# Moving the attention-output transposes from the projection bank into the two transpose banks, with new places for the output product, the projections and the residual add

A Trainium2 kernel in raw Bass, reviewed for correctness before it was run.

## The reference

~~~python
import numpy as np
import jax
import jax.numpy as jnp
def _softmax(x, axis=-1):
    return jax.nn.softmax(x, axis=axis)
def _gelu(x):
    return jax.nn.gelu(x, approximate=True)
def _silu(x):
    return jax.nn.silu(x)
def _sigmoid(x):
    return jax.nn.sigmoid(x)
def _layernorm(x, axis=-1, eps=1e-05):
    m = jnp.mean(x, axis=axis, keepdims=True)
    v = jnp.var(x, axis=axis, keepdims=True)
    return (x - m) / jnp.sqrt(v + eps)
def _scatter_add(tgt, idx, src, axis=0):
    return tgt.at[idx].add(src)
def _segment_sum(src, seg, n):
    return jax.ops.segment_sum(src, seg, n)
kernel_name = 'mk_seq_preln_d1_jaxref_r8_9b32d2'
def setup_inputs(seed: int=0):
    np.random.seed(seed)
    _w = jnp.asarray
    def _L0_attn_setup():
        import jax, jax.numpy as jnp
        import numpy as np
        B, S, E = (2, 256, 256)
        H, KVH, D = (32, 8, 64)
        ROPE_THETA = 10000.0
        def apply_rope(t, pos):
            d = t.shape[-1]
            half = d // 2
            inv_freq = 1.0 / ROPE_THETA ** (jnp.arange(half, dtype=jnp.float32) / half)
            ang = pos[:, None].astype(jnp.float32) * inv_freq[None, :]
            cos = jnp.cos(ang)[None, None]
            sin = jnp.sin(ang)[None, None]
            t1, t2 = (t[..., :half], t[..., half:])
            return jnp.concatenate([t1 * cos - t2 * sin, t1 * sin + t2 * cos], axis=-1).astype(t.dtype)
        key = jax.random.key(seed)
        ks = jax.random.split(key, 5)
        sc = 1.0 / np.sqrt(E)
        return {'x': jax.random.normal(ks[0], (B, S, E), jnp.float32), 'Wq': jax.random.normal(ks[1], (E, H * D), jnp.float32) * sc, 'Wk': jax.random.normal(ks[2], (E, KVH * D), jnp.float32) * sc, 'Wv': jax.random.normal(ks[3], (E, KVH * D), jnp.float32) * sc, 'Wo': jax.random.normal(ks[4], (H * D, E), jnp.float32) * sc}
    _L0_attn_in = _L0_attn_setup()
    def _L0_ffn_setup():
        import jax, jax.numpy as jnp
        import numpy as np
        EPS = 1e-07
        def per_token_quant_int8(x, eps=EPS):
            absmax = jnp.max(jnp.abs(x), axis=-1, keepdims=True)
            scale = jnp.maximum(absmax, eps) / 127.0
            q = jnp.clip(jnp.round(x / scale), -128, 127).astype(jnp.int8)
            return (q, scale)
        key = jax.random.key(seed)
        k1, k2, k3, k4 = jax.random.split(key, 4)
        B, S, IN, OUT = (4, 512, 256, 256)
        x = jax.random.normal(k1, (B, S, IN), dtype=jnp.float32)
        weight = jax.random.randint(k2, (OUT, IN), -127, 128, dtype=jnp.int32).astype(jnp.int8)
        w_scale = jax.random.uniform(k3, (OUT, 1), dtype=jnp.float32) * 0.01 + 0.0001
        bias = jax.random.normal(k4, (OUT,), dtype=jnp.float32)
        return {'x': x, 'weight': weight, 'w_scale': w_scale, 'bias': bias}
    _L0_ffn_in = _L0_ffn_setup()
    _d = {'L0_attn_x': _L0_attn_in['x'], 'L0_attn_Wq': _L0_attn_in['Wq'], 'L0_attn_Wk': _L0_attn_in['Wk'], 'L0_attn_Wv': _L0_attn_in['Wv'], 'L0_attn_Wo': _L0_attn_in['Wo'], 'L0_ffn_weight': _L0_ffn_in['weight'], 'L0_ffn_w_scale': _L0_ffn_in['w_scale'], 'L0_ffn_bias': _L0_ffn_in['bias']}
    _x0 = _d['L0_attn_x']
    _d['L0_attn_x'] = jax.random.normal(jax.random.fold_in(jax.random.key(seed), 1), (4, 512, 256), dtype=_x0.dtype)
    del _x0
    return _d
def reference(L0_attn_x, L0_attn_Wq, L0_attn_Wk, L0_attn_Wv, L0_attn_Wo, L0_ffn_weight, L0_ffn_w_scale, L0_ffn_bias):
    def _L0_attn_ref(x, Wq, Wk, Wv, Wo):
        import jax, jax.numpy as jnp
        import numpy as np
        B, S, E = (2, 256, 256)
        H, KVH, D = (32, 8, 64)
        ROPE_THETA = 10000.0
        def apply_rope(t, pos):
            d = t.shape[-1]
            half = d // 2
            inv_freq = 1.0 / ROPE_THETA ** (jnp.arange(half, dtype=jnp.float32) / half)
            ang = pos[:, None].astype(jnp.float32) * inv_freq[None, :]
            cos = jnp.cos(ang)[None, None]
            sin = jnp.sin(ang)[None, None]
            t1, t2 = (t[..., :half], t[..., half:])
            return jnp.concatenate([t1 * cos - t2 * sin, t1 * sin + t2 * cos], axis=-1).astype(t.dtype)
        b, s, _ = x.shape
        g = H // KVH
        q = (x @ Wq).reshape(b, s, H, D).transpose(0, 2, 1, 3)
        k = (x @ Wk).reshape(b, s, KVH, D).transpose(0, 2, 1, 3)
        v = (x @ Wv).reshape(b, s, KVH, D).transpose(0, 2, 1, 3)
        pos = jnp.arange(s)
        q = apply_rope(q, pos)
        k = apply_rope(k, pos)
        k = jnp.repeat(k, g, axis=1)
        v = jnp.repeat(v, g, axis=1)
        scores = jnp.einsum('bhqd,bhkd->bhqk', q, k) / jnp.sqrt(jnp.float32(D))
        causal = jnp.tril(jnp.ones((s, s), dtype=bool))
        scores = jnp.where(causal[None, None], scores, jnp.finfo(x.dtype).min)
        attn = jax.nn.softmax(scores, axis=-1)
        out = jnp.einsum('bhqk,bhkd->bhqd', attn, v)
        out = out.transpose(0, 2, 1, 3).reshape(b, s, H * D)
        return out @ Wo
    def _L0_ffn_ref(x, weight, w_scale, bias):
        import jax, jax.numpy as jnp
        import numpy as np
        EPS = 1e-07
        def per_token_quant_int8(x, eps=EPS):
            absmax = jnp.max(jnp.abs(x), axis=-1, keepdims=True)
            scale = jnp.maximum(absmax, eps) / 127.0
            q = jnp.clip(jnp.round(x / scale), -128, 127).astype(jnp.int8)
            return (q, scale)
        q, in_scale = per_token_quant_int8(x)
        acc = jnp.einsum('bsk,nk->bsn', q, weight, preferred_element_type=jnp.int32)
        out = acc.astype(jnp.float32) * in_scale * w_scale[:, 0] + bias
        return out.astype(jnp.float16)
    x = L0_attn_x
    x = x + _L0_attn_ref(_layernorm(x, axis=-1), L0_attn_Wq, L0_attn_Wk, L0_attn_Wv, L0_attn_Wo)
    x = x + _L0_ffn_ref(_layernorm(x, axis=-1), L0_ffn_weight, L0_ffn_w_scale, L0_ffn_bias)
    return x
_drawn_inputs = setup_inputs
def setup_inputs(seed=0):
    import zlib
    import numpy as np
    out = dict(_drawn_inputs(seed))
    spreads = {}
    factors = {}
    for name, (base, spread) in spreads.items():
        noise = np.random.default_rng([zlib.crc32(name.encode()), seed]).standard_normal(out[name].shape)
        drawn = base * np.exp(spread * noise) if base else spread * noise
        out[name] = jnp.asarray(drawn.astype(out[name].dtype))
    for name, factor in factors.items():
        out[name] = (out[name] * factor).astype(out[name].dtype)
    return out
~~~

## The kernel before

This version passed the check below.

Parts that the change does not touch are left out, as marked.

~~~python
import numpy as np
import concourse.bass as bass
from concourse import mybir
from contextlib import ExitStack
BATCH, SEQ, EMB = 4, 512, 256
HEADS, KV_HEADS, HEAD_DIM = 32, 8, 64
GROUP_HEADS = HEADS // KV_HEADS
LN_EPS, QUANT_EPS, QUANT_MAX = 1e-5, 1e-7, 127.0
P = 128
TOK_TILES = BATCH * SEQ // P
Q_TILES = SEQ // P
K_TILES = EMB // P
STEPS = BATCH * KV_HEADS
UNITS = Q_TILES * GROUP_HEADS
PROJ_TILES = 3
KEYS = 2
GROUP_COLS = (GROUP_HEADS + 2) * HEAD_DIM
LAG = 3
ATTEND_LAG = 2
PROJECT_AT = {0: 0, 1: 1, 4: 2}
ROTATE_AT = {3: 0, 4: 1, 7: 2}
HIGH_AT = {6: 0, 7: 1, 10: 2}
MASKED = -3.0e38
PROB_SCALE = 2.0 ** 14
VALUE_SCALE = 2.0 ** 10
EXPONENT_BITS = 0x7F800000
LEAST_SUM = 1e-30
ROUND_MAGIC = 1.5 * 2.0 ** 23
HI, LO = 0, 1
WO_STAGES = 6
WO_CHUNKS = HEADS * HEAD_DIM // (2 * P)
LN_STEPS = 5
def attention_ffn_kernel(nc: bass.Bass, x: bass.AP, w_group: bass.AP, w_value: bass.AP, w_out: bass.AP,
                         ffn_weight: bass.AP, ffn_scale: bass.AP, ffn_bias: bass.AP,
                         cos_table: bass.AP, sin_table: bass.AP, out: bass.AP):
    f32, f32r, bf16, f16 = mybir.dt.float32, mybir.dt.float32r, mybir.dt.bfloat16, mybir.dt.float16
    ALU, ACT, AX = mybir.AluOpType, mybir.ActivationFunctionType, mybir.AxisListType
# ... lines 38 to 40 left out
    with ctx:
        def sb(name, shape, dt):
            return ctx.enter_context(nc.sbuf_tensor(name, shape, dt))
        def pb(name):
            return ctx.enter_context(nc.psum_tensor(name, [P, 512], f32))
        def sem(name):
            return ctx.enter_context(nc.semaphore(name))
        ident = sb("ident", [P, P], f32)
        ident_b = sb("ident_b", [P, P], bf16)
        mask = sb("mask", [P, P], bf16)
# ... lines 51 to 54 left out
        sin = sb("sin", [P, SEQ], f32)
        resid = sb("resid", [P, TOK_TILES, EMB], f32)
        xT = sb("xT", [P, 2, K_TILES, TOK_TILES * P], f32r)
        value = sb("value", [P, 2, TOK_TILES, KV_HEADS * HEAD_DIM], f16)
        wo = sb("wo", [P, 2, HEADS * HEAD_DIM // P, EMB], f32r)
        wv = sb("wv", [P, 2, K_TILES, KV_HEADS * HEAD_DIM], f32r)
        wg_raw = [sb(f"wg_raw{n}", [P, K_TILES, GROUP_COLS], f32) for n in range(2)]
        wg = [sb(f"wg{n}", [P, 2, K_TILES, GROUP_COLS], f32r) for n in range(2)]
        vg = [sb(f"vg{n}", [P, 2, Q_TILES, HEAD_DIM], f16) for n in range(2)]
        qT = [sb(f"qT{n}", [P, GROUP_HEADS, SEQ], f32r) for n in range(2)]
        kT = [sb(f"kT{n}", [P, 2, SEQ], f32r) for n in range(2)]
# ... lines 66 to 106 left out
        vg_loaded = [sem(f"vg_loaded{n}") for n in range(2)]
        wv_hi, wv_lo, wo_hi, wo_lo = sem("wv_hi"), sem("wv_lo"), sem("wo_hi"), sem("wo_lo")
        wg_hi, wg_lo = sem("wg_hi"), sem("wg_lo")
        stats_done, aggr_done, ln_step, root_done = sem("stats_done"), sem("aggr_done"), sem("ln_step"), sem("root_done")
        xn_ready, xn_turned, xT_hi, xT_lo = sem("xn_ready"), sem("xn_turned"), sem("xT_hi"), sem("xT_lo")
        v_done, v_hi, v_lo = sem("v_done"), sem("v_hi"), sem("v_lo")
        wv_step, wv_summed, pow_spread, pow_kept = sem("wv_step"), sem("wv_summed"), sem("pow_spread"), sem("pow_kept")
        proj_done, raw_kept = sem("proj_done"), sem("raw_kept")
        swapped = [sem(f"swapped{n}") for n in range(PROJ_TILES)]
        rope_first, rope_second, rope_done, hi_kept, lo_kept = sem("rope_first"), sem("rope_second"), sem("rope_done"), sem("hi_kept"), sem("lo_kept")
        q_placed = [sem(f"q_placed{n}") for n in range(2)]
        scores_done, max_done, exp_done = sem("scores_done"), sem("max_done"), sem("exp_done")
        turned, probT_hi, probT_lo, pv_done = sem("turned"), sem("probT_hi"), sem("probT_lo"), sem("pv_done")
        inv_done, o_normed, o_turned = sem("inv_done"), sem("o_normed"), sem("o_turned")
        oT_hi, oT_lo, wo_done, resid_added = sem("oT_hi"), sem("oT_lo"), sem("wo_done"), sem("resid_added")
        fw_cast, fw_turned, fwT_kept = sem("fw_cast"), sem("fw_turned"), sem("fwT_kept")
        amax_done, quant_step, q_ready, q_turned = sem("amax_done"), sem("quant_step"), sem("q_ready"), sem("q_turned")
        qT_kept, ffn_done, ffn_step, out_ready, stored = sem("qT_kept"), sem("ffn_done"), sem("ffn_step"), sem("out_ready"), sem("stored")
        block = ctx.enter_context(nc.Block())
        LAST = STEPS // 2 - 1
        def all_steps(eng, body):
            body(0, 0, True, False)
            body(0, 1, False, False)
            with eng.Fori(1, LAST) as it:
                body(it, 0, False, False)
                body(it, 1, False, False)
            body(LAST, 0, False, False)
            body(LAST, 1, False, True)
        def following(it, par):
            return (it, 1) if par == 0 else (it + 1, 0)
        def tile_no(it, par, j):
            return it * (2 * PROJ_TILES) + (PROJ_TILES * par + j), j, it * 2 + par
        def unit_no(it, par, u):
            return it * (2 * UNITS) + (par * UNITS + u)
        def part_no(it, par, v):
            return it * (2 * Q_TILES) + (par * Q_TILES + v)
        def query_part(it, par, v):
            if v >= 0:
                return it, par, v
            return (it - 1, 1, v + Q_TILES) if par == 0 else (it, 0, v + Q_TILES)
        def query_tile(v):
            return Q_TILES - 1 - v
        @block.sync
        def _(sp):
            for k in range(K_TILES):
                sp.dma_start(raw[k][:, :], w_value[k * P:(k + 1) * P, :]).then_inc(wv_loaded, 16)
            for b in range(BATCH):
                sp.dma_start(resid[:, b * Q_TILES:(b + 1) * Q_TILES, :],
                             x_tiles[:, b * Q_TILES:(b + 1) * Q_TILES, :]).then_inc(x_loaded, 16)
            sp.dma_start(cos[:, :], cos_table).then_inc(tables_loaded, 16)
            sp.dma_start(sin[:, :], sin_table).then_inc(tables_loaded, 16)
            sp.dma_start(fw_raw[:, :, :], ffn_weight.rearrange("(t p) k -> p t k", p=P)).then_inc(ffn_loaded, 16)
            sp.dma_start(fscale[:, :], ffn_scale.rearrange("n o -> o n").partition_broadcast(P)).then_inc(ffn_loaded, 16)
            sp.dma_start(fbias[:, :], ffn_bias.rearrange("(o n) -> o n", o=1).partition_broadcast(P)).then_inc(ffn_loaded, 16)
            for c in range(WO_CHUNKS):
                if c >= WO_STAGES:
                    sp.wait_ge(wo_lo, c - WO_STAGES + 1)
                sp.dma_start(wo_stage[c % WO_STAGES].rearrange("p (t n) -> p t n", n=EMB),
                             w_out[c * 2 * P:(c + 1) * 2 * P, :].rearrange("(t p) n -> p t n", p=P))\
                    .then_inc(wo_loaded[c % WO_STAGES], 16)
            def swap_halves(it, par, j):
                T, ring, _ = tile_no(it, par, j)
                sp.wait_ge(raw_kept, T + 1)
                for q in range(4):
                    o = q ^ 1
                    sp.dma_start(swp[ring][32 * q:32 * q + 32, :], raw[ring][32 * o:32 * o + 32, :])\
                        .then_inc(swapped[ring], 16)
            def place_queries(it, par, j):
                T, _, _ = tile_no(it, par, j)
# ... lines 176 to 186 left out
            projected(0, 0)
            def step(it, par, first, last):
                if not last:
                    projected(*following(it, par))
# ... lines 191 to 196 left out
        def _(pool):
# ... lines 198 to 204 left out
            def load_values(it, par):
# ... lines 206 to 209 left out
                if not (isinstance(it, int) and it == 0):
                    pool.wait_ge(pv_done, unit_no(it, par, -UNITS))
                for a in (HI, LO):
                    nc.gpsimd.dma_start(vg[par][:, a, :, :], value[:, a, bass.ds(b * Q_TILES, Q_TILES),
# ... lines 214 to 217 left out
            nc.gpsimd.memset(ones[:, :], 1.0).then_inc(const_ready, 1)
            nc.gpsimd.memset(ident[:, :], 0.0).then_inc(const_zeroed, 1)
            nc.gpsimd.memset(ident_b[:, :], 0.0).then_inc(const_zeroed, 1)
            nc.gpsimd.memset(mask[:, :], 0.0).then_inc(const_zeroed, 1)
# ... lines 222 to 228 left out
            def split_group_weights(it, par):
# ... lines 230 to 233 left out
                nc.gpsimd.tensor_tensor(wg[par][:, HI, :, :], wg_raw[par][:, :, :],
                                        zero[:, :].unsqueeze(2).broadcast_to([P, K_TILES, GROUP_COLS]),
                                        ALU.add).then_inc(wg_hi, 1)
                pool.wait_ge(wg_hi, t + 1)
                nc.gpsimd.tensor_tensor(wg[par][:, LO, :, :], wg_raw[par][:, :, :],
                                        wg[par][:, HI, :, :].bitcast(f32), ALU.subtract).then_inc(wg_lo, 1)
            for par in range(2):
                split_group_weights(0, par)
            def rotate_second(it, par, j):
                T, ring, use = tile_no(it, par, j)
                pool.wait_ge(swapped[ring], use * 64 + 64)
                nc.gpsimd.tensor_tensor(swp[ring][:, :], swp[ring][:, :], sin[:, :], ALU.mult).then_inc(rope_second, 1)
                pool.wait_ge(rope_second, T + 1)
                pool.wait_ge(rope_first, T + 1)
                nc.gpsimd.tensor_tensor(raw[ring][:, :], raw[ring][:, :], swp[ring][:, :], ALU.add).then_inc(rope_done, 1)
            def keep_low(it, par, j):
                T, ring, _ = tile_no(it, par, j)
                pool.wait_ge(hi_kept, T + 1)
                high, low = (kT[par][:, HI, :], kT[par][:, LO, :]) if j == KEYS else (q_hi[j], q_lo[j])
                nc.gpsimd.tensor_tensor(low, raw[ring][:, :], high.bitcast(f32), ALU.subtract).then_inc(lo_kept, 1)
            def rotate_and_split(it, par):
                rotate_second(it, par, 0)
# ... lines 256 to 262 left out
            load_values(0, 0)
            def step(it, par, first, last):
                more = not (isinstance(it, int) and it == LAST)
                if more:
# ... lines 267 to 274 left out
        def _(pe):
            def turn_xn(t):
# ... lines 277 to 282 left out
                last.then_inc(xn_turned, 1)
            def split_product(out_ap, left, right, n):
                for k in range(n):
                    for a, b in ((HI, HI), (HI, LO), (LO, HI)):
# ... lines 287 to 305 left out
            for g in range(KV_HEADS):
                for a in range(2):
                    last = nc.tensor.matmul(x_bank[HEAD_DIM * a:HEAD_DIM * (a + 1), g:g + 1],
                                            wv_pow[:, g * HEAD_DIM:(g + 1) * HEAD_DIM], ident[:, 0:1],
                                            start=True, stop=True)
            last.then_inc(pow_spread, 1)
# ... lines 312 to 317 left out
            for n in range(K_TILES):
                for k in range(K_TILES):
                    last = nc.tensor.transpose(o_bank[:, :].bitcast(bf16)[:, k * EMB + n * P:k * EMB + (n + 1) * P],
                                               fw_b[:, n, k * P:(k + 1) * P], ident_b[:, :])
            last.then_inc(fw_turned, 1)
            def project(it, par, j):
                b = (it * 2 + par) // KV_HEADS
                cols = slice(j * P, (j + 1) * P)
                if j == 0:
                    pe.wait_ge(wg_lo, it * 2 + (par + 1))
                split_product(x_bank[:, :],
                              lambda a, k: wg[par][:, a, k, cols],
                              lambda c, k: xT[:, c, k, bass.ds(b * SEQ, SEQ)], K_TILES).then_inc(proj_done, 1)
            def scores(it, par, u):
                i, h = query_tile(u // GROUP_HEADS), u % GROUP_HEADS
                U, n = unit_no(it, par, u), (i + 1) * P
                if not (isinstance(U, int) and U < 4):
                    pe.wait_ge(exp_done, U - 3)
                if u == 0:
                    pe.wait_ge(lo_kept, tile_no(it, par, KEYS)[0] + 1)
                if u in (0, 2):
                    pe.wait_ge(q_placed[h // 2], it * 128 + (64 * par + 64))
                bank, q = s_bank[(par * UNITS + u) % 4], qT[par][:, h, i * P:(i + 1) * P]
                nc.tensor.matmul(bank[:, 0:n], q, kT[par][:, HI, 0:n], start=True, stop=False)
                nc.tensor.matmul(bank[:, 0:n], q, kT[par][:, LO, 0:n], start=False, stop=False)
                nc.tensor.matmul(bank[:, i * P:n], ident_b[:, :], mask[:, :], start=False, stop=True)\
                    .then_inc(scores_done, 1)
            def turn(it, par, u):
                i, U, ring = query_tile(u // GROUP_HEADS), unit_no(it, par, u), u % 2
                pe.wait_ge(exp_done, U + 1)
                if not (isinstance(U, int) and U < 2):
                    pe.wait_ge(probT_lo, U - 1)
                for k in range(i + 1):
                    last = nc.tensor.transpose(t_bank[ring][:, k * P:(k + 1) * P],
                                               prob[ring][:, k * P:(k + 1) * P], ident[:, :])
                last.then_inc(turned, 1)
            def attend(it, par, u):
                h, U, ring, i = u % GROUP_HEADS, unit_no(it, par, u), u % 4, query_tile(u // GROUP_HEADS)
                pe.wait_ge(probT_lo, U + 1)
                if u == 0:
                    pe.wait_ge(vg_loaded[par], it * 32 + 32)
                if h == 0 and not (isinstance(U, int) and U == 0):
                    pe.wait_ge(o_normed, part_no(it, par, u // GROUP_HEADS))
                for k in range(i + 1):
                    for a, b in ((HI, HI), (HI, LO), (LO, HI)):
                        last = nc.tensor.matmul(o_bank[:, h * HEAD_DIM:(h + 1) * HEAD_DIM],
                                                probT[ring][:, a, k * P:(k + 1) * P], vg[par][:, b, k, :],
                                                start=(k == 0 and (a, b) == (HI, HI)),
                                                stop=(k == i and (a, b) == (LO, HI)))
                last.then_inc(pv_done, 1)
            def turn_output(it, par, v):
                J = part_no(it, par, v)
                pe.wait_ge(o_normed, J + 1)
                if not (isinstance(J, int) and J == 0):
                    pe.wait_ge(resid_added, J)
                for a in range(2):
                    last = nc.tensor.transpose(x_bank[:, a * P:(a + 1) * P], o_norm[:, a * P:(a + 1) * P], ident[:, :])
                last.then_inc(o_turned, 1)
            def out_product(it, par, v):
                g, J = (it * 2 + par) % KV_HEADS, part_no(it, par, v)
                pe.wait_ge(oT_lo, J + 1)
                split_product(x_bank[:, EMB:2 * EMB],
                              lambda a, k: oT[:, a, k * P:(k + 1) * P],
                              lambda c, k: wo[:, c, g * 2 + k, :], 2).then_inc(wo_done, 1)
            for j in range(PROJ_TILES):
                if j >= 1:
                    pe.wait_ge(raw_kept, j)
                project(0, 0, j)
            pe.wait_ge(xT_lo, TOK_TILES)
            for u in range(LAG):
                scores(0, 0, u)
            def step(it, par, first, last):
                nit, npar = following(it, par)
                T = it * 6 + (3 * par + 3)
                J = part_no(it, par, 0)
                for u in range(UNITS):
                    if u + LAG < UNITS:
                        scores(it, par, u + LAG)
                    elif not last:
                        scores(nit, npar, u + LAG - UNITS)
                    turn(it, par, u)
                    if u >= ATTEND_LAG:
                        attend(it, par, u - ATTEND_LAG)
                    elif not first:
                        attend(it - 1 if par == 0 else it, 1 - par, UNITS + u - ATTEND_LAG)
                    if u in PROJECT_AT and not last:
                        j = PROJECT_AT[u]
                        if j == 1 or first:
                            pe.wait_ge(raw_kept, T + j)
                        else:
                            pe.wait_ge(resid_added, J - 1 if j == 0 else J)
                        project(nit, npar, j)
                    if u % 4 == 2 and not (first and u == 2):
                        if u == 2 and not last:
                            pe.wait_ge(raw_kept, T + 2)
                        if u == 6 and not last:
                            pe.wait_ge(raw_kept, T + 3)
                        turn_output(*query_part(it, par, u // 4 - 1))
                    if u % 4 == 3 and not (first and u == 3):
                        if first and u == 7:
                            pe.wait_ge(wo_lo, WO_CHUNKS)
                        out_product(*query_part(it, par, u // 4 - 1))
            all_steps(pe, step)
            for u in range(UNITS - ATTEND_LAG, UNITS):
                attend(LAST, 1, u)
            turn_output(LAST, 1, Q_TILES - 1)
            out_product(LAST, 1, Q_TILES - 1)
            def turn_quant(t):
                pe.wait_ge(q_ready, t + 1)
                if t >= 2:
                    pe.wait_ge(qT_kept, t - 1)
                for k in range(K_TILES):
                    last = nc.tensor.transpose(t_bank[t % 2][:, :].bitcast(bf16)[:, k * P:(k + 1) * P],
                                               qi[t % 2][:, k * P:(k + 1) * P], ident_b[:, :])
                last.then_inc(q_turned, 1)
            def ffn_product(t):
                pe.wait_ge(qT_kept, t + 1)
                if t >= 4:
                    pe.wait_ge(ffn_step, 3 * (t - 4) + 1)
                for k in range(K_TILES):
                    last = nc.tensor.matmul(s_bank[t % 4][:, 0:EMB], qiT[t % 2][:, k, :], fwT[:, k, :],
                                            start=(k == 0), stop=(k == K_TILES - 1))
                last.then_inc(ffn_done, 1)
# ... lines 441 to 447 left out
        def _(act):
            for k in range(K_TILES):
                act.wait_ge(wv_step, K_TILES + 4 + k)
                nc.scalar.activation(wv[:, HI, k, :], raw[k][:, :], ACT.Copy).then_inc(wv_hi, 1)
            def keep_value(t):
                act.wait_ge(v_done, t + 1)
                nc.scalar.activation(value[:, HI, t, :], t_bank[t % 2][:, :], ACT.Copy).then_inc(v_hi, 1)
            def scale_wo(c):
                if c == 0:
                    act.wait_ge(pow_kept, 1)
                act.wait_ge(wo_loaded[c % WO_STAGES], 16 * (c // WO_STAGES) + 16)
                nc.scalar.activation(wo[:, HI, 2 * c:2 * c + 2, :].rearrange("p t n -> p (t n)"), wo_stage[c % WO_STAGES],
                                     ACT.Copy, scale=pow_rows[:, c:c + 1]).then_inc(wo_hi, 1)
            def root(n):
                act.wait_ge(ln_step, n)
                nc.scalar.activation(root_t[:, :], ve[:, :], ACT.Sqrt).then_inc(root_done, 1)
            root(1)
            for t in range(TOK_TILES):
                act.wait_ge(xn_turned, t + 1)
                nc.scalar.activation(xT[:, HI, :, t * P:(t + 1) * P],
                                     s_bank[t % 4][:, 0:EMB].rearrange("p (k n) -> p k n", k=K_TILES),
                                     ACT.Copy).then_inc(xT_hi, 1)
                if t >= 1:
                    keep_value(t - 1)
# ... lines 472 to 474 left out
            act.wait_ge(fw_turned, 1)
            nc.scalar.activation(fwT[:, :, :].rearrange("p k n -> p (k n)"), o_bank[:, :].bitcast(bf16)[:, 0:2 * EMB],
                                 ACT.Copy).then_inc(fwT_kept, 1)
            def keep_raw(it, par, j):
                T, ring, _ = tile_no(it, par, j)
                act.wait_ge(proj_done, T + 1)
                if not (isinstance(T, int) and T < PROJ_TILES):
                    act.wait_ge(lo_kept, T - 2)
                nc.scalar.activation(raw[ring][:, :], x_bank[:, :], ACT.Copy,
                                     scale=(1.0 if j == KEYS else HEAD_DIM ** -0.5)).then_inc(raw_kept, 1)
            def keep_high(it, par, j):
                T, ring, _ = tile_no(it, par, j)
                act.wait_ge(rope_done, T + 1)
                if not (isinstance(it, int) and it == 0):
                    act.wait_ge(scores_done, unit_no(it, par, -UNITS))
                if j < KEYS and not (isinstance(T, int) and T < PROJ_TILES):
                    act.wait_ge(q_placed[j], it * 128 + 64 * par)
                dst = kT[par][:, HI, :] if j == KEYS else q_hi[j]
                nc.scalar.activation(dst, raw[ring][:, :], ACT.Copy).then_inc(hi_kept, 1)
            def exponentials(it, par, u):
                U, n = unit_no(it, par, u), (query_tile(u // GROUP_HEADS) + 1) * P
                slot = par * UNITS + u
                act.wait_ge(max_done, U + 1)
                if not (isinstance(U, int) and U < 2):
                    act.wait_ge(turned, U - 1)
                nc.scalar.activation(prob[u % 2][:, 0:n], s_bank[slot % 4][:, 0:n], ACT.Exp,
                                     bias=neg_max[:, slot % 4:slot % 4 + 1],
                                     accum_out=row_sum[:, slot:slot + 1]).then_inc(exp_done, 1)
            def keep_probT(it, par, u):
                U, n = unit_no(it, par, u), (query_tile(u // GROUP_HEADS) + 1) * P
                act.wait_ge(turned, U + 1)
                if not (isinstance(U, int) and U < 4):
                    act.wait_ge(pv_done, U - 3)
                nc.scalar.activation(probT[u % 4][:, HI, 0:n], t_bank[u % 2][:, 0:n], ACT.Copy,
                                     scale=PROB_SCALE).then_inc(probT_hi, 1)
            def keep_oT(it, par, v):
                J = part_no(it, par, v)
                act.wait_ge(o_turned, J + 1)
                if not (isinstance(J, int) and J == 0):
                    act.wait_ge(wo_done, J)
                nc.scalar.activation(oT[:, HI, :], x_bank[:, 0:EMB], ACT.Copy).then_inc(oT_hi, 1)
            for j in range(PROJ_TILES):
                keep_raw(0, 0, j)
                if j >= 1:
                    keep_high(0, 0, j - 1)
            keep_high(0, 0, 2)
            act.wait_ge(wo_lo, WO_CHUNKS)
            for u in range(LAG - 1):
                exponentials(0, 0, u)
            def step(it, par, first, last):
                nit, npar = following(it, par)
                for u in range(UNITS):
                    keep_probT(it, par, u)
                    if u + LAG - 1 < UNITS:
                        exponentials(it, par, u + LAG - 1)
                    elif not last:
                        exponentials(nit, npar, u + LAG - 1 - UNITS)
                    if u in PROJECT_AT and not last:
                        keep_raw(nit, npar, PROJECT_AT[u])
                    if u in HIGH_AT and not last:
                        keep_high(nit, npar, HIGH_AT[u])
                    if u % 4 == 2 and not (first and u == 2):
                        keep_oT(*query_part(it, par, u // 4 - 1))
            all_steps(act, step)
            keep_oT(LAST, 1, Q_TILES - 1)
            root(2 + LN_STEPS)
            for t in range(TOK_TILES):
# ... lines 542 to 544 left out
                nc.scalar.activation(qiT[t % 2][:, :, :].rearrange("p k n -> p (k n)"),
                                     t_bank[t % 2][:, :].bitcast(bf16)[:, 0:EMB], ACT.Copy).then_inc(qT_kept, 1)
        @block.vector
        def _(dve):
            def normaliser(n):
                nc.vector.tensor_scalar(ve[:, :], mean_var[:, :, 1], LN_EPS, None, ALU.add).then_inc(ln_step, 1)
                dve.wait_ge(root_done, n + 1)
                at = n * (LN_STEPS + 1) + 1
                for out_ap, fn in (
                    (tmp, lambda o: nc.vector.reciprocal(o, root_t[:, :])),
                    (tmp, lambda o: nc.vector.tensor_tensor(o, tmp[:, :], ve[:, :], ALU.mult)),
                    (tmp, lambda o: nc.vector.tensor_tensor(o, tmp[:, :], root_t[:, :], ALU.add)),
                    (tmp, lambda o: nc.vector.tensor_scalar(o, tmp[:, :], 0.5, None, ALU.mult)),
                    (rstd, lambda o: nc.vector.reciprocal(o, tmp[:, :])),
# ... lines 559 to 587 left out
            dve.wait_ge(pow_spread, 1)
            nc.vector.tensor_copy(pow_rows[:, :], x_bank[:, 0:KV_HEADS]).then_inc(pow_kept, 1)
            statistics(0)
            def value_low(t):
# ... lines 592 to 594 left out
            def wo_low(c):
                dve.wait_ge(wo_hi, c + 1)
                nc.vector.scalar_tensor_tensor(out=wo[:, LO, 2 * c:2 * c + 2, :].rearrange("p t n -> p (t n)"),
                                               in0=wo_stage[c % WO_STAGES], scalar=pow_rows[:, c:c + 1],
                                               in1=wo[:, HI, 2 * c:2 * c + 2, :].rearrange("p t n -> p (t n)").bitcast(f32),
                                               op0=ALU.mult, op1=ALU.subtract).then_inc(wo_lo, 1)
            def normalise(t):
                if t >= 2:
# ... lines 603 to 607 left out
            for k in range(K_TILES):
                dve.wait_ge(wv_hi, k + 1)
                nc.vector.tensor_tensor(wv[:, LO, k, :], raw[k][:, :], wv[:, HI, k, :].bitcast(f32),
                                        ALU.subtract).then_inc(wv_lo, 1)
            for t in range(TOK_TILES):
                dve.wait_ge(xT_hi, t + 1)
                cols = slice(t * P, (t + 1) * P)
                nc.vector.tensor_tensor(xT[:, LO, :, cols],
                                        s_bank[t % 4][:, 0:EMB].rearrange("p (k n) -> p k n", k=K_TILES),
                                        xT[:, HI, :, cols].bitcast(f32), ALU.subtract).then_inc(xT_lo, 1)
                if t + 2 < TOK_TILES:
                    normalise(t + 2)
                if t >= 1:
                    value_low(t - 1)
                if t % 2 == 1:
                    wo_low(t // 2)
            value_low(TOK_TILES - 1)
            dve.wait_ge(ffn_loaded, 48)
            nc.vector.tensor_copy(fw_b[:, :, :], fw_raw[:, :, :].bitcast(mybir.dt.int8)).then_inc(fw_cast, 1)
            dve.wait_ge(tables_loaded, 32)
            def rotate_first(it, par, j):
                T, ring, use = tile_no(it, par, j)
                dve.wait_ge(swapped[ring], use * 64 + 64)
                nc.vector.tensor_tensor(raw[ring][:, :], raw[ring][:, :], cos[:, :], ALU.mult).then_inc(rope_first, 1)
            def keep_probT_low(it, par, u):
                U, n = unit_no(it, par, u), (query_tile(u // GROUP_HEADS) + 1) * P
                dve.wait_ge(probT_hi, U + 1)
                nc.vector.scalar_tensor_tensor(out=probT[u % 4][:, LO, 0:n], in0=t_bank[u % 2][:, 0:n], scalar=PROB_SCALE,
                                               in1=probT[u % 4][:, HI, 0:n], op0=ALU.mult, op1=ALU.subtract)\
                    .then_inc(probT_lo, 1)
            def maxima(it, par, u):
                U, slot, n = unit_no(it, par, u), (par * UNITS + u) % 4, (query_tile(u // GROUP_HEADS) + 1) * P
                dve.wait_ge(scores_done, U + 1)
                nc.vector.tensor_reduce(neg_max[:, slot:slot + 1], s_bank[slot][:, 0:n], AX.X, ALU.max,
                                        negate=True).then_inc(max_done, 1)
            def normalise_output(it, par, v):
                J = part_no(it, par, v)
                at = par * UNITS + v * GROUP_HEADS
                dve.wait_ge(pv_done, J * GROUP_HEADS + GROUP_HEADS)
                if not (isinstance(J, int) and J == 0):
                    dve.wait_ge(o_normed, J)
                nc.vector.reciprocal(row_inv[:, :], row_sum[:, at:at + GROUP_HEADS]).then_inc(inv_done, 1)
                dve.wait_ge(inv_done, J + 1)
                if not (isinstance(J, int) and J == 0):
                    dve.wait_ge(o_turned, J)
                heads = lambda ap: ap.rearrange("p (h d) -> p h d", d=HEAD_DIM)
                nc.vector.scalar_tensor_tensor(out=heads(o_norm[:, :]), in0=heads(o_bank[:, 0:GROUP_HEADS * HEAD_DIM]),
                                               scalar=1.0 / (PROB_SCALE * VALUE_SCALE),
                                               in1=row_inv[:, :].unsqueeze(2).broadcast_to([P, GROUP_HEADS, HEAD_DIM]),
                                               op0=ALU.mult, op1=ALU.mult).then_inc(o_normed, 1)
            def keep_oT_low(it, par, v):
                J = part_no(it, par, v)
                dve.wait_ge(oT_hi, J + 1)
                nc.vector.tensor_tensor(oT[:, LO, :], x_bank[:, 0:EMB], oT[:, HI, :].bitcast(f32),
                                        ALU.subtract).then_inc(oT_lo, 1)
            def add_product(it, par, v):
                J = part_no(it, par, v)
                b = (it * 2 + par) // KV_HEADS
                dve.wait_ge(wo_done, J + 1)
                if not (isinstance(J, int) and J == 0):
                    dve.wait_ge(resid_added, J)
                tile = resid[:, bass.ds(b * Q_TILES + query_tile(v), 1), :].rearrange("p o n -> p (o n)")
                nc.vector.tensor_tensor(tile, x_bank[:, EMB:2 * EMB], tile, ALU.add).then_inc(resid_added, 1)
            for j in range(PROJ_TILES):
                rotate_first(0, 0, j)
            for u in range(LAG):
                maxima(0, 0, u)
            def step(it, par, first, last):
                nit, npar = following(it, par)
                for u in range(UNITS):
                    if u % 4 == 0 and not (first and u < 8):
                        add_product(*query_part(it, par, u // 4 - 2))
                    if u + LAG < UNITS:
                        maxima(it, par, u + LAG)
                    elif not last:
                        maxima(nit, npar, u + LAG - UNITS)
                    if u % 4 == 3 and not (first and u == 3):
                        keep_oT_low(*query_part(it, par, u // 4 - 1))
                    if u % 4 == 1 and not (first and u == 1):
                        normalise_output(*query_part(it, par, u // 4 - 1))
                    keep_probT_low(it, par, u)
                    if u in ROTATE_AT and not last:
                        rotate_first(nit, npar, ROTATE_AT[u])
            all_steps(dve, step)
            add_product(LAST, 1, Q_TILES - 2)
            normalise_output(LAST, 1, Q_TILES - 1)
            keep_oT_low(LAST, 1, Q_TILES - 1)
            add_product(LAST, 1, Q_TILES - 1)
            dve.wait_ge(resid_added, STEPS * Q_TILES)
            statistics(1)
            for t in range(TOK_TILES):
# ... lines 699 to 710 left out
            def quantise(t):
# ... lines 712 to 717 left out
                nc.vector.tensor_scalar(qb, qa, -QUANT_MAX - 1.0, ROUND_MAGIC,
                                        ALU.max, ALU.add).then_inc(quant_step, 1)
                dve.wait_ge(quant_step, at + 2)
                if t >= 2:
# ... lines 722 to 724 left out
            def finish(t):
# ... lines 726 to 732 left out
                if t >= 1:
                    dve.wait_ge(out_ready, t)
                nc.vector.tensor_tensor(ffn16[:, :], scaled, fbias[:, :], ALU.add).then_inc(ffn_step, 2)
                dve.wait_ge(ffn_step, 3 * t + 3)
                nc.vector.tensor_tensor(resid[:, t, :], resid[:, t, :], ffn16[:, :], ALU.add).then_inc(out_ready, 1)
            quantise(0)
            quantise(1)
# ... lines 740 to 743 left out
_OUTS = [((BATCH, SEQ, EMB), "float32")]
# ... lines 745 to 751 left out
def kernel(**inputs):
# ... lines 753 to 764 left out
    for name, v in ins:
        arrays[f"in_{name}"] = v
        args.append(nc.dram_tensor(f"in_{name}", v.shape, mybir.dt.from_np(v.dtype), kind="ExternalInput").ap())
    for i, (shape, dtype) in enumerate(_OUTS):
        args.append(nc.dram_tensor(f"out_{i}", shape, mybir.dt.from_np(np.dtype(dtype)), kind="ExternalOutput").ap())
# ... lines 770 to 773 left out
~~~

## The change

The change takes the transposes of the normalised attention output out of `x_bank` and puts them into the two `t_bank` banks, in turn with the probability transposes. In the step loop `x_bank` then carries only the projections of the next step and the output product. The output product of a query part moves to two units after its transposes, so TensorE need not wait at once for the split of `oT`. Projections, rotations and high-part copies move two units later so that each use of `x_bank` finds the previous one drained.

~~~diff
--- before.py
+++ after.py
@@ -16,11 +16,11 @@
 KEYS = 2
 GROUP_COLS = (GROUP_HEADS + 2) * HEAD_DIM
 LAG = 3
 ATTEND_LAG = 2
-PROJECT_AT = {0: 0, 1: 1, 4: 2}
-ROTATE_AT = {3: 0, 4: 1, 7: 2}
-HIGH_AT = {6: 0, 7: 1, 10: 2}
+PROJECT_AT = {2: 0, 3: 1, 6: 2}
+ROTATE_AT = {5: 0, 6: 1, 9: 2}
+HIGH_AT = {8: 0, 9: 1, 12: 2}
 MASKED = -3.0e38
 PROB_SCALE = 2.0 ** 14
 VALUE_SCALE = 2.0 ** 10
 EXPONENT_BITS = 0x7F800000
@@ -145,8 +145,12 @@
                 return it, par, v
             return (it - 1, 1, v + Q_TILES) if par == 0 else (it, 0, v + Q_TILES)
         def query_tile(v):
             return Q_TILES - 1 - v
+        def unit_bank(u):
+            return t_bank[(u + (u + 1) // 4) % 2]
+        def output_bank(v):
+            return t_bank[v % 2]
         @block.sync
         def _(sp):
             for k in range(K_TILES):
                 sp.dma_start(raw[k][:, :], w_value[k * P:(k + 1) * P, :]).then_inc(wv_loaded, 16)
@@ -345,11 +349,14 @@
             def turn(it, par, u):
                 i, U, ring = query_tile(u // GROUP_HEADS), unit_no(it, par, u), u % 2
                 pe.wait_ge(exp_done, U + 1)
                 if not (isinstance(U, int) and U < 2):
-                    pe.wait_ge(probT_lo, U - 1)
+                    if u % 4:
+                        pe.wait_ge(probT_lo, U if u % 4 == 3 else U - 1)
+                    elif not (isinstance(U, int) and U == 4):
+                        pe.wait_ge(oT_lo, part_no(it, par, u // 4) - 1)
                 for k in range(i + 1):
-                    last = nc.tensor.transpose(t_bank[ring][:, k * P:(k + 1) * P],
+                    last = nc.tensor.transpose(unit_bank(u)[:, k * P:(k + 1) * P],
                                                prob[ring][:, k * P:(k + 1) * P], ident[:, :])
                 last.then_inc(turned, 1)
             def attend(it, par, u):
                 h, U, ring, i = u % GROUP_HEADS, unit_no(it, par, u), u % 4, query_tile(u // GROUP_HEADS)
@@ -365,19 +372,18 @@
                                                 start=(k == 0 and (a, b) == (HI, HI)),
                                                 stop=(k == i and (a, b) == (LO, HI)))
                 last.then_inc(pv_done, 1)
             def turn_output(it, par, v):
-                J = part_no(it, par, v)
-                pe.wait_ge(o_normed, J + 1)
-                if not (isinstance(J, int) and J == 0):
-                    pe.wait_ge(resid_added, J)
+                at_end = isinstance(it, int) and (it, par, v) == (LAST, 1, Q_TILES - 1)
+                pe.wait_ge(probT_lo, unit_no(it, par, UNITS if at_end else 4 * v + 6))
+                pe.wait_ge(o_normed, part_no(it, par, v) + 1)
                 for a in range(2):
-                    last = nc.tensor.transpose(x_bank[:, a * P:(a + 1) * P], o_norm[:, a * P:(a + 1) * P], ident[:, :])
+                    last = nc.tensor.transpose(output_bank(v)[:, a * P:(a + 1) * P], o_norm[:, a * P:(a + 1) * P], ident[:, :])
                 last.then_inc(o_turned, 1)
             def out_product(it, par, v):
                 g, J = (it * 2 + par) % KV_HEADS, part_no(it, par, v)
                 pe.wait_ge(oT_lo, J + 1)
-                split_product(x_bank[:, EMB:2 * EMB],
+                split_product(x_bank[:, 0:EMB],
                               lambda a, k: oT[:, a, k * P:(k + 1) * P],
                               lambda c, k: wo[:, c, g * 2 + k, :], 2).then_inc(wo_done, 1)
             for j in range(PROJ_TILES):
                 if j >= 1:
@@ -395,33 +401,37 @@
                         scores(it, par, u + LAG)
                     elif not last:
                         scores(nit, npar, u + LAG - UNITS)
                     turn(it, par, u)
-                    if u >= ATTEND_LAG:
-                        attend(it, par, u - ATTEND_LAG)
-                    elif not first:
-                        attend(it - 1 if par == 0 else it, 1 - par, UNITS + u - ATTEND_LAG)
                     if u in PROJECT_AT and not last:
                         j = PROJECT_AT[u]
                         if j == 1 or first:
                             pe.wait_ge(raw_kept, T + j)
                         else:
                             pe.wait_ge(resid_added, J - 1 if j == 0 else J)
                         project(nit, npar, j)
+                    if u % 4 == 0 and not (first and u < 8):
+                        if u in (4, 8) and not last:
+                            pe.wait_ge(raw_kept, T + (2 if u == 4 else 3))
+                        else:
+                            pe.wait_ge(resid_added, J + (u // 4 - 2))
+                        if first and u == 8:
+                            pe.wait_ge(wo_lo, WO_CHUNKS)
+                        out_product(*query_part(it, par, u // 4 - 2))
+                    attended = u - ATTEND_LAG
+                    if attended >= 0:
+                        attend(it, par, attended)
+                    elif not first:
+                        attend(it - 1 if par == 0 else it, 1 - par, attended + UNITS)
                     if u % 4 == 2 and not (first and u == 2):
-                        if u == 2 and not last:
-                            pe.wait_ge(raw_kept, T + 2)
-                        if u == 6 and not last:
-                            pe.wait_ge(raw_kept, T + 3)
                         turn_output(*query_part(it, par, u // 4 - 1))
-                    if u % 4 == 3 and not (first and u == 3):
-                        if first and u == 7:
-                            pe.wait_ge(wo_lo, WO_CHUNKS)
-                        out_product(*query_part(it, par, u // 4 - 1))
             all_steps(pe, step)
             for u in range(UNITS - ATTEND_LAG, UNITS):
                 attend(LAST, 1, u)
+            pe.wait_ge(resid_added, STEPS * Q_TILES - 2)
+            out_product(LAST, 1, Q_TILES - 2)
             turn_output(LAST, 1, Q_TILES - 1)
+            pe.wait_ge(resid_added, STEPS * Q_TILES - 1)
             out_product(LAST, 1, Q_TILES - 1)
             def turn_quant(t):
                 pe.wait_ge(q_ready, t + 1)
                 if t >= 2:
@@ -504,16 +514,16 @@
                 U, n = unit_no(it, par, u), (query_tile(u // GROUP_HEADS) + 1) * P
                 act.wait_ge(turned, U + 1)
                 if not (isinstance(U, int) and U < 4):
                     act.wait_ge(pv_done, U - 3)
-                nc.scalar.activation(probT[u % 4][:, HI, 0:n], t_bank[u % 2][:, 0:n], ACT.Copy,
+                nc.scalar.activation(probT[u % 4][:, HI, 0:n], unit_bank(u)[:, 0:n], ACT.Copy,
                                      scale=PROB_SCALE).then_inc(probT_hi, 1)
             def keep_oT(it, par, v):
                 J = part_no(it, par, v)
                 act.wait_ge(o_turned, J + 1)
                 if not (isinstance(J, int) and J == 0):
                     act.wait_ge(wo_done, J)
-                nc.scalar.activation(oT[:, HI, :], x_bank[:, 0:EMB], ACT.Copy).then_inc(oT_hi, 1)
+                nc.scalar.activation(oT[:, HI, :], output_bank(v)[:, 0:EMB], ACT.Copy).then_inc(oT_hi, 1)
             for j in range(PROJ_TILES):
                 keep_raw(0, 0, j)
                 if j >= 1:
                     keep_high(0, 0, j - 1)
@@ -631,9 +641,9 @@
                 nc.vector.tensor_tensor(raw[ring][:, :], raw[ring][:, :], cos[:, :], ALU.mult).then_inc(rope_first, 1)
             def keep_probT_low(it, par, u):
                 U, n = unit_no(it, par, u), (query_tile(u // GROUP_HEADS) + 1) * P
                 dve.wait_ge(probT_hi, U + 1)
-                nc.vector.scalar_tensor_tensor(out=probT[u % 4][:, LO, 0:n], in0=t_bank[u % 2][:, 0:n], scalar=PROB_SCALE,
+                nc.vector.scalar_tensor_tensor(out=probT[u % 4][:, LO, 0:n], in0=unit_bank(u)[:, 0:n], scalar=PROB_SCALE,
                                                in1=probT[u % 4][:, HI, 0:n], op0=ALU.mult, op1=ALU.subtract)\
                     .then_inc(probT_lo, 1)
             def maxima(it, par, u):
                 U, slot, n = unit_no(it, par, u), (par * UNITS + u) % 4, (query_tile(u // GROUP_HEADS) + 1) * P
@@ -657,26 +667,26 @@
                                                op0=ALU.mult, op1=ALU.mult).then_inc(o_normed, 1)
             def keep_oT_low(it, par, v):
                 J = part_no(it, par, v)
                 dve.wait_ge(oT_hi, J + 1)
-                nc.vector.tensor_tensor(oT[:, LO, :], x_bank[:, 0:EMB], oT[:, HI, :].bitcast(f32),
+                nc.vector.tensor_tensor(oT[:, LO, :], output_bank(v)[:, 0:EMB], oT[:, HI, :].bitcast(f32),
                                         ALU.subtract).then_inc(oT_lo, 1)
             def add_product(it, par, v):
                 J = part_no(it, par, v)
                 b = (it * 2 + par) // KV_HEADS
                 dve.wait_ge(wo_done, J + 1)
                 if not (isinstance(J, int) and J == 0):
                     dve.wait_ge(resid_added, J)
                 tile = resid[:, bass.ds(b * Q_TILES + query_tile(v), 1), :].rearrange("p o n -> p (o n)")
-                nc.vector.tensor_tensor(tile, x_bank[:, EMB:2 * EMB], tile, ALU.add).then_inc(resid_added, 1)
+                nc.vector.tensor_tensor(tile, x_bank[:, 0:EMB], tile, ALU.add).then_inc(resid_added, 1)
             for j in range(PROJ_TILES):
                 rotate_first(0, 0, j)
             for u in range(LAG):
                 maxima(0, 0, u)
             def step(it, par, first, last):
                 nit, npar = following(it, par)
                 for u in range(UNITS):
-                    if u % 4 == 0 and not (first and u < 8):
+                    if u % 4 == 1 and not (first and u < 8):
                         add_product(*query_part(it, par, u // 4 - 2))
                     if u + LAG < UNITS:
                         maxima(it, par, u + LAG)
                     elif not last:
~~~

## The check

The check is the build for the chip, then a run in the instruction-level simulator with its race detector on. The run must end, and the outputs must be finite and agree with the reference within bounds. The ways it can end:

A. it passes
B. a data race: two accesses to the same memory (SBUF, PSUM or DRAM) that nothing orders, a PSUM bank conflict among them
C. a semaphore race: a wait that different increments can meet, or an increment or clear that is not ordered with a wait and can change what the wait sees
D. deadlock or hang: instructions wait on each other for ever, whether the build finds the cycle, the simulator stops, or the run times out
E. NaN or inf turns up in an output or on the way
F. wrong values: finite, but they differ from the reference by more than the check allows
G. a read of memory that was never written or still holds another tile's data, or an access out of bounds
H. the build refuses the kernel: no space, an operand or instruction that the hardware rules do not allow, or a check of the builder such as low-precision accumulation
I. the chip stops the program with an error

## The review, before the run

**t_bank rotation (most changed).** `unit_bank(u)` gives, for u = 0..15, banks 0,1,0,0,1,0,1,1,0,1,0,0,1,0,1,1. `turn_output` runs after `turn(2)`, `turn(6)`, `turn(10)` and `turn(14)`, for v = 3 of the previous step, then 0, 1, 2, in banks 1,0,1,0. In PE order the 20 uses per step alternate strictly, across the step edge too. Each use must therefore wait for the use two places earlier.
- u%4 = 1 or 2: the earlier use is unit U-2. `probT_lo >= U - 1` covers it.
- u%4 = 3: the earlier use is unit U-1. `probT_lo >= U` covers it.
- u%4 = 0: the earlier use is an output part. `oT_lo >= part_no(it, par, u // 4) - 1` gives J-1, J, J+1, J+2 for u = 0, 4, 8, 12 (J = 4·step). These cover parts J-2, J-1, J, J+1, the right ones.
- U = 4 skips its wait. Its bank was last used by unit 1, and `turn(3)` has already waited for `probT_lo >= 3`.
- `turn_output` needs unit 4v+5, and `unit_no(..., 4 * v + 6)` is that count. For v = 3 it means unit 1 of the next step. At the end it is 512, covering unit 15 in bank 1.

ACT's reads are covered as well, since DVE waits for `probT_hi` or `oT_hi` before its own read. ACT and DVE therefore never read one of these banks together, which the Trainium skill's PSUM page calls a collision.

**x_bank.** The order in a middle step is out(J-2) at u=0, project 0 at 2, project 1 at 3, out(J-1) at 4, project 2 at 6, out(J) at 8, out(J+1) at 12. The waits are `resid_added` J-2, `resid_added` J-1, `raw_kept` T+1, `raw_kept` T+2, `resid_added` J, `raw_kept` T+3, `resid_added` J+1. Each names exactly the previous user.
- First step: `raw_kept` 3, 4, 5, 6, then `resid_added` 1. No output product runs before u=8.
- Last step: `resid_added` J-2, J-1, J, J+1. The tail then waits for 126 before out(126) and 127 before out(127).
- out(J) now starts a group in columns 0:256. Nothing else is open in that bank, so clearing its written bits is harmless.

**Deadlock.** Place every call by its u.
- PE(0) out(J-2) needs `oT_lo` from DVE(15) of the step before. DVE(1) `add_product` needs that out, and PE(2) project 0 needs DVE(1).
- PE(2) `turn_output(J-1)` needs `normalise_output` at DVE(1), which needs attend of unit 15 at PE(1).
- ACT(2) runs `keep_raw` before `keep_oT`. PE(2) projects before it turns the output, so the two agree.
- PE(4) `turn(4)` needs DVE(3), which needs ACT(2), whose `wo_done >= J-1` was met at PE(0). The same chain holds at 8, 12 and 0.
- PE(3) needs `keep_probT_low(2)` at DVE(2), which needs only PE(2) and ACT(2).
- The shift by two in `PROJECT_AT`, `ROTATE_AT` and `HIGH_AT` is uniform. `keep_high` of the keys lands at ACT(12), before the next step's scores at PE(13).
- Tail: attends, out(126), DVE add(126), normalise(127), turn, split, out(127). DVE's tail order matches.

**Counts.** `add_product` at u = 1, 5, 9, 13 covers parts J-2..J+1, and the tail adds 126 and 127, so `resid_added` reaches 128. `wo_done`, `o_turned` and `oT_lo` also total 128.

**Other buffers.** `oT` is still guarded by `wo_done >= J` and `o_norm` by `o_turned >= J`. `probT`, `prob`, `o_bank` and `vg` keep their waits. The `wo_lo` wait moved with the first out_product, to u=8. `turn_quant` reuses `t_bank` only after `q_ready`, which DVE raises after its last `keep_oT_low`.

**Indices and numerics.** Symbolic `it - 1` and negative offsets appear in forms already used. `at_end` tests `isinstance` first. Writes and reads of `[0:n]` and `[0:EMB]` match, and the arithmetic is unchanged.

**Least trust.** The u%4 = 0 wait in `turn` deserves the least trust, because it makes the probability pipeline depend on the output chain. The numbers above close it. The unshown SP and Pool order is a smaller risk, eased by the uniform shift.

A 88%, B 4%, C 1%, D 4%, E 0.5%, F 1%, G 0.5%, H 0.7%, I 0.3%
Forecast: A

## The result

The version passed the check.

## An earlier try

An earlier version of this change deadlocked:

~~~text
DeadlockException: Deadlock detected!
simulate(): machine quiescent with 6 timeline(s) still parked — deadlock:
  core 0 I-249: parked on SemWait { wait: SyncWait { sync_type: semaphore, id: 173, ant_name: Some("out_ready"), wait_mode: sem_ge_imm, wait_value: Some(1), wait_reg: None }, receive_overhead_ns: 0 }
  core 0 I-3189: parked on SemWait { wait: SyncWait { sync_type: semaphore, id: 154, ant_name: Some("probT_lo"), wait_mode: sem_ge_imm, wait_value: Some(514), wait_reg: None }, receive_overhead_ns: 12 }
  core 0 I-4310: parked on SemWait { wait: SyncWait { sync_type: semaphore, id: 158, ant_name: Some("o_turned"), wait_mode: sem_ge_imm, wait_value: Some(128), wait_reg: None }, receive_overhead_ns: 4 }
  core 0 I-5466: parked on SemWait { wait: SyncWait { sync_type: semaphore, id: 159, ant_name: Some("oT_hi"), wait_mode: sem_ge_imm, wait_value: Some(128), wait_reg: None }, receive_overhead_ns: 7 }
  core 0 I-5468: parked on DeviceAcquire { device: Engine { engine: DVE, component: WAIT_STAGE }, role: OTHER, parts: DeviceParts { mask: 65535, mode: 0 } }
[cut]
~~~

From that version to this one:

~~~diff
--- before.py
+++ after.py
@@ -367,19 +367,20 @@
                     pe.wait_ge(o_normed, part_no(it, par, u // GROUP_HEADS))
                 for k in range(i + 1):
                     for a, b in ((HI, HI), (HI, LO), (LO, HI)):
                         last = nc.tensor.matmul(o_bank[:, h * HEAD_DIM:(h + 1) * HEAD_DIM],
                                                 probT[ring][:, a, k * P:(k + 1) * P], vg[par][:, b, k, :],
                                                 start=(k == 0 and (a, b) == (HI, HI)),
                                                 stop=(k == i and (a, b) == (LO, HI)))
                 last.then_inc(pv_done, 1)
             def turn_output(it, par, v):
-                pe.wait_ge(probT_lo, unit_no(it, par, 4 * v + 6))
+                at_end = isinstance(it, int) and (it, par, v) == (LAST, 1, Q_TILES - 1)
+                pe.wait_ge(probT_lo, unit_no(it, par, UNITS if at_end else 4 * v + 6))
                 pe.wait_ge(o_normed, part_no(it, par, v) + 1)
                 for a in range(2):
                     last = nc.tensor.transpose(output_bank(v)[:, a * P:(a + 1) * P], o_norm[:, a * P:(a + 1) * P], ident[:, :])
                 last.then_inc(o_turned, 1)
             def out_product(it, par, v):
                 g, J = (it * 2 + par) % KV_HEADS, part_no(it, par, v)
                 pe.wait_ge(oT_lo, J + 1)
                 split_product(x_bank[:, 0:EMB],
                               lambda a, k: oT[:, a, k * P:(k + 1) * P],
~~~

## Which parts matter

Each of these was run through the same check:

- the change without its part at lines 349 to 374 (from `pe.wait_ge(probT_lo, U - 1)`) of the kernel before: failed with a data race ("PsumBankConflict: PSUM bank conflict (core 0): Activation READ(t_bank0) and the earlier DVE READ(t_bank0) both use PSUM bank 4, partitions 0-31, and nothing orders them: the earlier instruction is DVE instruction #117 and engine Activation is only synchronized with DVE instructions through #115. Two engines may not access one 2048-byte PSUM bank within the same 32-partition quadrant at the same time, reads included and whether or not their bytes overlap (here partitions 0-127 on DVE and 0-127 on Activation): the bank is one single-ported RAM per partitio")
- the change without its part at lines 379 to 419 (from `split_product(x_bank[:, EMB:2 * EMB],`) of the kernel before: deadlocked ("DeadlockException: Deadlock detected! / simulate(): machine quiescent with 12 timeline(s) still parked — deadlock: /   core 0 I-1227: parked on SemWait { wait: SyncWait { sync_type: semaphore, id: 138, ant_name: Some("raw_kept"), wait_mode: sem_ge_imm, wait_value: Some(8), wait_reg: None }, receive_overhead_ns: 12 }")
- the change without its part at lines 423 to 508 (from `turn_output(LAST, 1, Q_TILES - 1)`) of the kernel before: failed with a data race ("PsumBankConflict: PSUM bank conflict (core 0): PE WRITE(t_bank1) and the earlier Activation READ(t_bank1) both use PSUM bank 5, partitions 0-31, and nothing orders them: the earlier instruction is Activation instruction #60 and engine PE is only synchronized with Activation instructions through #59. Two engines may not access one 2048-byte PSUM bank within the same 32-partition quadrant at the same time, reads included and whether or not their bytes overlap (here partitions 0-127 on Activation and 0-127 on PE): the bank is one single-ported RAM per parti")

## Why

The result is a pass, so what needs explaining is why the moved bank uses stay ordered.

**Two transpose banks.** In a full step TensorE uses them in this order: units 0, 1, 2, the previous step's last part, then 3 to 6, part 0, 7 to 10, part 1, 11 to 14, part 2, 15. `unit_bank` and `output_bank` make these alternate, so each use must wait until the use two places back is drained.
- For u%4 of 1 or 2 that is unit U-2, covered by `probT_lo` at U-1.
- For u%4 of 3 it is unit U-1, which the old wait did not cover. `U if u % 4 == 3 else U - 1` supplies it.
- For u%4 of 0 it is an output part, covered by `oT_lo`.

ScalarE reads a unit only after `turned`. The same TensorE wait therefore also holds ScalarE's read behind VectorE's earlier read of that bank.

The run without the part at 349 to 374 reported a ScalarE read against an earlier VectorE read of `t_bank0`. The code allows exactly that. Units 2 and 3 are both read from bank 0, while the old wait before `turn(3)` covers only units 0 and 1. Leaving that part out also restores the old write banks, so the run does not isolate the wait.

**Readers and writer must name one bank.** The part at 423 to 508 includes the read in `keep_probT`. Left at `t_bank[u % 2]`, ScalarE reads unit 3 from bank 1, and TensorE then writes unit 4 to bank 1 with no wait on that read. The reported pair, a TensorE write of `t_bank1` against a ScalarE read, fits this. The tail lines in the same part were not tested apart.

**End of the kernel.** The earlier try waited for `unit_no(it, par, 4 * v + 6)` in every case. For it = 15, par = 1, v = 3 that is 480 + 16 + 18 = 514. VectorE's step loop raises `probT_lo` 32 × 16 = 512 times, and its tail never raises it. TensorE parks in `turn_output`, ScalarE then parks on `o_turned` 128 and VectorE on `oT_hi` 128, as the dump shows. With `at_end` the wait is 512, which also covers unit 15, the last user of that bank.

**Projection bank.** From the first step on, each use of `x_bank` waits for the previous one: output products for `raw_kept` T+2 or T+3 or for `resid_added`, projections for `resid_added` or `raw_kept` T+1 (in the first step, `raw_kept` T+j for each j).

The run without 379 to 419 keeps the new `PROJECT_AT` but the old waits. In step (0, 1), T is 6. At u = 2 TensorE issues project 0, bringing the projections to 3 + 3 + 1 = 7, and then meets `pe.wait_ge(raw_kept, T + 2)`, which is 8. The eighth projection is project 1 at u = 3, later on the same engine, so TensorE waits for its own later work. The dump has a park on `raw_kept` 8. SP's swap for tile 7 waits for the same value, but the eighth projection is what both lack.

**Not settled.** No run leaves out, on its own, the u%4 = 0 wait, the `U == 4` exemption, or either `resid_added` wait in the tail. No timing is shown, so whether the change is faster is open.

## On a chip

The pass says nothing about time, and no run above was on a chip. It also leaves the accuracy of `Exp` and `Sqrt` open: the Trainium skill's page "ScalarE: Activation LUTs" says these are table fits and gives `exp` errors of up to 165 ULP measured on trn2. Whether the simulator models that error is not shown, and the later rounding to int8 could turn a small difference into a whole quantisation step.

## The review in hindsight

The forecast was right. The step that decided it was listing all uses of the two banks in TensorE order and matching each wait to the use two places back, including "At the end it is 512", the wait that the earlier try had at 514 and hung on.

One argument was too thin. "ACT and DVE therefore never read one of these banks together" rests only on VectorE waiting for ScalarE within a unit. The opposite direction, a new ScalarE read against an older VectorE read, is the one that collided when the first part was left out. It is closed by TensorE's `probT_lo` or `oT_lo` wait followed by `turned` or `o_turned`. The list of waits contained this, but the sentence did not say it.

The strict alternation of 20 uses does not hold in the first step. It has no `turn_output` at u = 2, so units 2 and 3 follow each other in bank 0. The wait for `probT_lo` at U covers that too.

The place named as least trusted, the u%4 = 0 wait, is not where the earlier try failed. That was the end case of `turn_output`, which got two short sentences.

## What to carry to other kernels

When a new user joins a rotation of PSUM banks, list every use in the writer's order and match each wait to the use that last held that bank. Check both directions between the reading engines, since the race detector counts two unordered reads of one bank by two engines, in the same 32-partition quadrant, as a conflict. When a wait counts work of the next step, put numbers in for the last step: 514 against 512 increments hung an earlier version. When work moves to a later slot in a loop, move the waits that count it as well, or an engine may wait for something it issues only afterwards.
